# A change to a kernel

A Trainium2 kernel in raw Bass. Each change is traced through the code before it is run; then its result is given, and at the end why.

## The inputs

From the reference program:

~~~python
kernel_name = 'mk_conv_preact_d2_conv_nchw256_r2_f67811'
~~~

The reference program's inputs, by name, type and shape:

~~~text
x: float32 [2, 128, 128, 128]
L0_conv_qkv_w: float32 [384, 128]
L0_conv_qkv_b: float32 [384]
L0_conv_proj_w: float32 [128, 128]
L0_conv_proj_b: float32 [128]
L0_conv_bias_table: float32 [961, 8]
L1_conv_value_proj_w: float32 [128, 128]
L1_conv_value_proj_b: float32 [128]
L1_conv_offset_mask_w: float32 [216, 128]
L1_conv_offset_mask_b: float32 [216]
L1_conv_output_proj_w: float32 [128, 128]
L1_conv_output_proj_b: float32 [128]
~~~

## The kernel

This version passes the check below. Parts that the changes do not touch are left out, as marked.

~~~python
from contextlib import ExitStack
import concourse.bass as bass
from concourse import mybir
ALU = mybir.AluOpType
ACT = mybir.ActivationFunctionType
AX = mybir.AxisListType
F32 = mybir.dt.float32
BF16 = mybir.dt.bfloat16
I32 = mybir.dt.int32
U32 = mybir.dt.uint32
U16 = mybir.dt.uint16
B, C, H, W = 2, 128, 128, 128
PIX = H * W
P = 128
# ... lines 15 to 40 left out
G = 8
CG = C // G
OM = 3 * K2 * G
KG = K2 * G
TAPS = KS + 2
PAD = TAPS // 2
# ... lines 47 to 49 left out
YP = H + 2 * PAD
COLS = 4
GROUPS = W // COLS
LAG = 1
RES_LAG = 2
HALVES = COLS // 2
# ... lines 56 to 59 left out
INFO = 4
LEAD = 7
RING_O = 8
EPOCH = 4
EPOCHS = GROUPS // EPOCH
RING_E = 2
KI = COLS * KG
KE = EPOCH * KI
BLOCK = 16
LINES = EPOCH * COLS
HALF_UP = float(3 << 22)
PAIR = C + CG
# ... lines 72 to 77 stand in the diff
class Spot:
    def __init__(self, q, half, epoch, place):
        self.q, self.half, self.epoch, self.place = q, half, epoch, place
    def on(self, d):
        to = self.place + d
# ... lines 83 to 86 left out
    def has(self, d):
        return not isinstance(self.q, int) or 0 <= self.q + d < GROUPS
def ends_epoch(s, d):
    return (s.place + d) % EPOCH == EPOCH - 1
def first_spot(q):
    return Spot(q, q // 2, q // EPOCH, q % RING_O)
# ... lines 93 to 109 left out
def group_scales(nc, dve, moments, gst, gv, scale, shift, step, s0, part, p0, root, r0):
    nc.vector.tensor_copy(gst[:], moments).then_inc(step, 1)
    dve.wait_ge(step, count(s0 + 1))
    nc.vector.tensor_tensor(gv[:, 3:4], gst[:, 0:1], gst[:, 0:1], ALU.mult).then_inc(step, 1)
    dve.wait_ge(step, count(s0 + 2))
    nc.vector.tensor_tensor(gv[:, 2:3], gst[:, 1:2], gv[:, 3:4], ALU.subtract).then_inc(step, 1)
    dve.wait_ge(step, count(s0 + 3))
    nc.vector.tensor_scalar(gv[:, 0:1], gv[:, 2:3], GN_EPS, None, ALU.add).then_inc(part, 1)
    dve.wait_ge(root, count(r0 + 1))
    dve.wait_ge(part, count(p0 + 1))
    nc.vector.reciprocal(gv[:, 2:3], gv[:, 1:2]).then_inc(step, 1)
    dve.wait_ge(step, count(s0 + 4))
    nc.vector.tensor_tensor(gv[:, 3:4], gv[:, 2:3], gv[:, 2:3], ALU.mult).then_inc(step, 1)
    dve.wait_ge(step, count(s0 + 5))
    nc.vector.tensor_tensor(gv[:, 3:4], gv[:, 3:4], gv[:, 0:1], ALU.mult).then_inc(step, 1)
    dve.wait_ge(step, count(s0 + 6))
    nc.vector.tensor_scalar(gv[:, 3:4], gv[:, 3:4], -0.5, 1.5, ALU.mult, ALU.add).then_inc(step, 1)
    dve.wait_ge(step, count(s0 + 7))
    nc.vector.tensor_tensor(scale, gv[:, 2:3], gv[:, 3:4], ALU.mult).then_inc(step, 1)
    dve.wait_ge(step, count(s0 + 8))
    nc.vector.tensor_tensor(gv[:, 3:4], gst[:, 0:1], scale, ALU.mult).then_inc(step, 1)
    dve.wait_ge(step, count(s0 + 9))
    nc.vector.tensor_scalar(shift, gv[:, 3:4], -1.0, None, ALU.mult).then_inc(part, 1)
def sample_info(nc, pool, table, scratch, done):
    same, col = [0, KS], [1, KS]
    for i, (pattern, base, mult) in enumerate((([col, same, [0, G]], -1, 0), ([same, col, [0, G]], -1, 1),
                                               ([same, same, [1, G]], (PAD * YP + PAD) * G, 0),
                                               ([same, same, [1, G]], 0, G))):
        nc.gpsimd.iota(scratch[:, i, :], pattern=pattern, base=base, channel_multiplier=mult).then_inc(done, 1)
    pool.wait_ge(done, count(INFO))
    nc.gpsimd.tensor_copy(table.rearrange("p j i -> p i j"), scratch[:]).then_inc(done, 1)
    pool.wait_ge(done, count(INFO + 1))
    nc.gpsimd.tensor_scalar(table[:, :, 0:2], table[:, :, 0:2], -0.5, None, ALU.add).then_inc(done, 1)
class Fixed:
    def __init__(self, nc, ctx):
        def sb(name, shape, dt=F32):
            return ctx.enter_context(nc.sbuf_tensor(name, shape, dt))
# ... lines 147 to 161 left out
        self.far_at = sb("far_at", [P, RING_E, 2, 9], I32)
        self.pix_at = sb("pix_at", [P, 1])
        self.line_at = sb("line_at", [P, 1])
        self.row_at = sb("row_at", [P, 1])
        self.first_at = sb("first_at", [P, EPOCHS, 2])
        self.sum_at = sb("sum_at", [P, B * EPOCHS])
def fixed_tiles(nc, pool, fixed, scratch, consts):
# ... lines 169 to 172 left out
    nc.gpsimd.memset(fixed.far_at[:].rearrange("p e i n -> p (e i n)"), 0).then_inc(consts, 1)
# ... lines 174 to 182 left out
    pix, line, index = fixed.pix_at[:], fixed.line_at[:], fixed.row_at[:]
# ... lines 184 to 225 left out
def attention(nc, x, w_qkv, b_qkv, bv_row, rel_rev, attended, rel_rows, parts_dram, info_out, far_sums, vals, fixed, late_weights,
              b_om):
    with ExitStack() as ctx:
        def sb(name, shape, dt=F32):
            return ctx.enter_context(nc.sbuf_tensor(name, shape, dt))
        counted = []
        def sem(name):
            counted.append(ctx.enter_context(nc.semaphore(name)))
            return counted[-1]
# ... lines 235 to 263 left out
        on = sb("on", [P, 4, 2, C])
# ... lines 265 to 324 left out
        pool_passed = sem("pool_passed")
# ... lines 326 to 500 left out
        def _(pe):
# ... lines 502 to 535 left out
            def turn(p, n):
# ... lines 537 to 680 left out
        def _(dve):
# ... lines 682 to 727 left out
            def norm(win, w, par, k):
# ... lines 729 to 734 left out
                for half in range(2):
                    nc.vector.tensor_tensor(on[:, 2 * par + w, half, :].rearrange("p (h c) -> p h c", h=NH),
                                            x_view[:, half, :, 0:HD],
                                            rsum[:, half * NH:(half + 1) * NH].unsqueeze(2)
                                            .to_broadcast([P, NH, HD]), ALU.mult).then_inc(norm_done, 1)
# ... lines 740 to 777 left out
def deformable(nc, x, attended, fixed, vals, off_out, key_out, info_out, far_sums, out):
    with ExitStack() as ctx:
        def sb(name, shape, dt=F32):
            return ctx.enter_context(nc.sbuf_tensor(name, shape, dt))
        counted = []
        def sem(name):
            counted.append(ctx.enter_context(nc.semaphore(name)))
            return counted[-1]
# ... lines 786 to 788 left out
        keytab, far_at, row_at, first_at, sum_at = fixed.keytab, fixed.far_at, fixed.row_at, fixed.first_at, fixed.sum_at
# ... lines 790 to 800 left out
        off = sb("off", [P, RING_O, COLS, KG, 3])
        hat = sb("hat", [P, 3, COLS, 2 * KG])
        size = sb("size", [P, COLS, 2 * KG])
        reach = sb("reach", [P, COLS, KG])
# ... lines 805 to 808 left out
        far = sb("far", [P, RING_E, 8])
        at8 = sb("at8", [P, 8])
        least = sb("least", [P, RING_E])
# ... lines 812 to 842 stand in the diff
        key_left = sb("key_left", [1, KI], I32)
        om_ps = ctx.enter_context(nc.psum_tensor("om_ps", [P, 2, 512], F32))
        sum_ps = ctx.enter_context(nc.psum_tensor("sum_ps", [P, 2, COLS * H], F32))
        wt_ps = ctx.enter_context(nc.psum_tensor("wt_ps", [P, HALVES, 512], F32))
# ... lines 847 to 854 left out
        x1_ready = sem("x1_ready")
        g_step = sem("g_step")
        g_sum = sem("g_sum")
# ... lines 858 to 864 stand in the diff
        v_in = [sem("v_in0"), sem("v_in1")]
        xn_ready = sem("dxn_ready")
        om_done = sem("om_done")
        off_ready = sem("off_ready")
        dist_ready = sem("dist_ready")
        det_step = sem("det_step")
# ... lines 871 to 874 left out
        key_ready = sem("key_ready")
# ... lines 876 to 879 left out
        cnt_ready = sem("cnt_ready")
# ... lines 881 to 885 left out
        far_done = sem("far_done")
# ... lines 887 to 892 left out
        sp_passed = sem("d_sp_passed")
        pool_passed = sem("d_pool_passed")
        dve_passed = sem("d_dve_passed")
# ... lines 896 to 904 stand in the diff
        X_IN = 4
        lines = x1[:].rearrange("p (y x) -> p y x", x=W)
        NA = H // COLS
        LOADS = ((W + AHEAD_V + 1) // 2, (W + AHEAD_V) // 2)
# ... lines 909 to 931 left out
        def _(sp):
            start_counts(sp, counted)
            sp.sem_inc(off_stored, 16 * RING_O)
            for b in range(B):
# ... lines 936 to 940 left out
                def load_lines(image, a):
                    n, earlier = a % X_IN, image * (NA // X_IN) + a // X_IN
                    sp.wait_ge(x_in[n], count(16 * earlier))
                    sp.dma_start(x1[:, a * (COLS * W):(a + 1) * (COLS * W)],
                                 at(x, image * (C * PIX) + a * (COLS * W), [[PIX, P], [1, COLS * W]])).then_inc(x_in[n], 16)
                def store_lines(s):
# ... lines 947 to 949 left out
                    sp.wait_ge(stored[s.place % 2], count(16 * (b * (GROUPS // 2) + s.half)))
                    if not isinstance(s.q, int):
                        sp.sem_inc(sp_passed, 1)
                    sp.dma_start(at(out, b * (C * PIX) + s.q * (COLS * W), [[PIX, P], [1, COLS * W]]),
                                 x1[:, bass.ds(s.q * (COLS * W), COLS * W)]) \
                      .then_inc(stored[s.place % 2], 16)
                def next_lines(s):
                    sp.wait_ge(stored[s.place % 2], count(16 * (b * (GROUPS // 2) + s.half + 1)))
# ... lines 958 to 983 left out
                def store_offsets(s):
# ... lines 985 to 987 left out
                    sp.wait_ge(far_done, count(b * EPOCHS + s.epoch + 1))
                    sp.sem_inc(sp_passed, 1)
                    sp.wait_ge(off_stored, count(16 * (n + RING_O)))
                    sp.dma_start(at(off_out[s.epoch_slot()], s.place % EPOCH * (COLS * W * KG * 3),
                                    [[KG * 3, P], [W * KG * 3, COLS], [1, KG * 3]]),
# ... lines 993 to 999 stand in the diff
                    if not isinstance(s.q, int):
                        sp.sem_inc(sp_passed, 1)
                    sp.dma_start(at(key_out[s.epoch_slot()], s.place % EPOCH * (COLS * W * KG), [[KG, P], [W * KG, COLS], [1, KG]]),
                                 found[:, par]).then_inc(found_out[par], 16)
                def load_keys(s):
                    n = b * EPOCHS + s.epoch
                    for par in range(2):
                        sp.wait_ge(found_out[par], count(16 * (b * (GROUPS // 2) + EPOCH // 2 * (s.epoch + 1))))
                        if not isinstance(s.q, int):
                            sp.sem_inc(sp_passed, 1)
                    sp.wait_ge(far_done, count(n + 1))
# ... lines 1011 to 1017 left out
                def load_far(s):
                    par = s.place % 2
                    sp.wait_ge(far_done, count(b * EPOCHS + s.epoch + 1 + RING_E))
# ... lines 1021 to 1026 left out
                def store_values(v, slot, turn):
                    sp.wait_ge(vrow_ready, count(b * GROUPS + v + 2))
                    sp.dma_start(at(vals, ((PAD + v * COLS) * YP + PAD) * C,
                                    [[C, P], [YP * C, COLS], [1, C]]), vrow[:, slot]).then_inc(vrow_out[slot], 16)
# ... lines 1031 to 1036 left out
                    if isinstance(v, int) and V_FIRST - ATTS <= v < V_FIRST:
                        n = v - V_FIRST + ATTS
                        if n == 0:
                            for first in range(2):
                                sp.wait_ge(vrow_out[first], count(b * (4 * GROUPS) + 16))
                        load_column(n, n, b * LOADS[n % 2] + n // 2)
                each_step(sp, store_values)
                for slot in range(VROWS):
                    sp.wait_ge(vrow_out[slot], count((b + 1) * (4 * GROUPS)))
# ... lines 1046 to 1048 left out
                def columns(s):
                    for r in range(COLS):
                        n = COLS * s.q + r
                        sp.wait_ge(prod_ready, count(2 * (b * W + n)))
# ... lines 1053 to 1068 left out
                if b + 1 < B:
                    sp.wait_ge(prod_ready, count(2 * (b + 1) * W))
                    for a in range(ATTS):
                        sp.dma_start(att[:, a], at(attended, ((b + 1) * NA + a) * (COLS * W * C),
                                                   [[C, P], [W * C, COLS], [1, C]])).then_inc(att_in[a], 16)
                for q in range(GROUPS - RES_LAG - 1, GROUPS):
                    store_lines(first_spot(q))
                if b + 1 < B:
                    for q in range(GROUPS - RES_LAG - 2, GROUPS):
                        next_lines(first_spot(q))
            for par in range(2):
                sp.wait_ge(stored[par], count(16 * B * (GROUPS // 2)))
# ... lines 1081 to 1086 stand in the diff
                        pool.wait_ge(x_in[n], count(16 * (b * (NA // X_IN) + i + 1)))
                        pool.sem_inc(pool_passed, 1)
                        rows = lines[:, bass.ds((X_IN * i + n) * COLS, COLS), :]
                        nc.gpsimd.tensor_tensor(rows, rows, bproj_sb[:].unsqueeze(1).to_broadcast([P, COLS, W]),
                                                ALU.add).then_inc(b_added, 1)
                pool.wait_ge(g_sq, count(2 * b + 2))
                pool.sem_inc(pool_passed, 1)
                def normalise(v):
# ... lines 1095 to 1110 stand in the diff
                    ins.then_inc(far_step, 1)
                def settle():
                    pool.wait_ge(far_step, steps[0])
                def then(ins):
                    step(ins)
                    settle()
                def restart():
                    steps[0] = 0
                    pool.sem_clear(far_step)
                def gather(dst, src, index, signal, offset=0):
                    pool.indirect_dma_start(out=dst, out_offset=None, in_=src,
                                            in_offset=bass.IndirectOffsetOnAxis(ap=index.bitcast(U32), axis=0),
                                            element_offset=offset).then_inc(signal, 16)
                table = vals.rearrange("x y (g c) -> (x y g) c", c=CG)
# ... lines 1125 to 1167 stand in the diff
                        restart()
                        then(nc.gpsimd.tensor_copy(some_keys[:], keys[:, slot, bass.ds(u * KI, KI)]))
                        then(nc.gpsimd.tensor_scalar(rest[:], some_keys[:], least[:, slot:slot + 1], None, ALU.is_lt))
                        then(nc.gpsimd.tensor_tensor(some_keys[:], some_keys[:], rest[:], ALU.mult))
                        then(nc.gpsimd.tensor_reduce(key_sum[:], some_keys[:], AX.C, ALU.add))
                        then(nc.gpsimd.tensor_copy(key_left[:], key_sum[:]))
                        with pool.Fori(0, KI) as j:
                            left = pool.value_load(key_left[0:1, bass.ds(j, 1)], min_val=0, max_val=P * KE)
# ... lines 1176 to 1215 stand in the diff
            pe.sem_inc(v_done, 1)
            pe.sem_inc(sum_done, 2 * 2)
            pe.sem_inc(t_done, RING_F)
            with pe.Fori(0, B) as b:
                with pe.Fori(0, NA // ATTS) as i:
                    for place in range(ATTS):
                        a = b * NA + ATTS * i + place
                        pe.wait_ge(att_in[place], count(16 * (b * (NA // ATTS) + i + 1)))
# ... lines 1224 to 1230 left out
                def offsets(q, src):
                    n = b * GROUPS + q
                    if not isinstance(q, int) or q >= AHEAD_OFF:
                        pe.wait_ge(xn_ready, count(b * (GROUPS - AHEAD_OFF) + q - AHEAD_OFF + 1))
# ... lines 1235 to 1241 left out
                    mm.then_inc(om_done, 1)
                def weights(q, half):
                    n = b * GROUPS + q
                    pe.wait_ge(tt_ready, count(n + 1))
                    if not isinstance(q, int) or q > 0:
                        pe.wait_ge(prod_ready, count(2 * (b * W + COLS * q + 2 * half + 2 - COLS)))
                    nc.tensor.matmul(wt_ps[:, half, 0:2 * TAP_W], bom_ones[:], no_col[:].to_broadcast([P, 2 * TAP_W]),
                                     start=True, stop=False)
                    acc = wt_ps[:, half, 0:2 * TAP_W].rearrange("p (r a k) -> p r a k", r=2, a=TAPS)
                    for jx in range(3):
                        for jy in range(3):
                            mm = nc.tensor.matmul(acc[:, :, jx:jx + KS, jy * G:(jy + KS) * G], ident[:],
                                                  tt[:, jx, jy, 2 * half:2 * half + 2].rearrange(
                                                      "p r (a k) -> p r a k", a=KS),
                                                  start=False, stop=(jx + jy == 4))
                    mm.then_inc(wt_ready, 1)
# ... lines 1258 to 1275 left out
                def turn(s):
# ... lines 1277 to 1282 left out
                def project(s):
                    n = b * GROUPS + s.q
                    pe.wait_ge(ssum_ready, count(n + 2))
                    pe.wait_ge(res_ready, count(n))
                    nc.tensor.matmul(out_ps[:], wout_sb[:], ssum[:, s.place % RING_S], start=True, stop=True) \
# ... lines 1288 to 1294 stand in the diff
                    taps(s.q, par, 1)
                    if s.has(LEAD - 1) and ends_epoch(s, LEAD - 1):
                        count_far(s.on(LEAD - 1).epoch)
                    if s.has(1):
                        weights(s.on(1).q, 0)
                    taps(s.q, par, 2)
                    if s.has(-LAG):
                        turn(s.on(-LAG))
                    if s.has(LEAD + 1):
                        offsets(s.on(LEAD + 1).q, xn[:, (s.place + LEAD + 1) % 2])
# ... lines 1305 to 1314 stand in the diff
                                              start=True, stop=True)
                    mm.then_inc(v_done, 1)
                    if isinstance(v, int):
                        if v < AHEAD_OFF:
                            offsets(v, xv[:, slot])
# ... lines 1320 to 1326 stand in the diff
                for q in range(GROUPS - 2 * LAG, GROUPS):
                    project(first_spot(q))
        @block.scalar
        def _(act):
            act.sem_inc(ssum_ready, 1)
            with act.Fori(0, B) as b:
# ... lines 1333 to 1335 left out
                def normalise(q, par, older):
                    act.wait_ge(om_done, count(older))
# ... lines 1338 to 1345 left out
                def read_offsets(s):
                    n = b * GROUPS + s.q
                    act.wait_ge(om_done, count(n + 1))
                    act.wait_ge(off_stored, count(16 * (n + 1)))
                    act.sem_inc(act_passed, 1)
# ... lines 1351 to 1357 stand in the diff
                    if 0 in steps:
                        act.wait_ge(tt_ready, count(n))
                    for j in [j for j in steps if j < 3]:
                        nc.scalar.activation(xy(hat[:, j]), xy_off(s), ACT.Abs,
# ... lines 1362 to 1366 left out
                def read_sums(q, place):
# ... lines 1368 to 1371 left out
                    nc.scalar.copy(ssum[:, place], sum_ps[:, place % 2]).then_inc(ssum_ready, 1)
                def group(s):
                    if s.has(LEAD):
                        read_offsets(s.on(LEAD))
                    if s.has(LEAD + 1):
                        normalise(s.on(LEAD + 1).q, (s.place + LEAD + 1) % 2, b * GROUPS + s.q + LEAD)
                    if s.has(2):
                        hats(s.on(2))
# ... lines 1380 to 1386 stand in the diff
                                act.wait_ge(om_done, count(b * GROUPS + AHEAD_OFF))
                            elif v - XVS < AHEAD_OFF:
                                act.wait_ge(om_done, count(b * GROUPS + v - XVS + 1))
                        src = lines[:, v * COLS:(v + 1) * COLS, :] if isinstance(v, int) else \
                            lines[:, bass.ds(v * COLS, COLS), :]
                        nc.scalar.activation(xv[:, slot], src, ACT.Identity, bias=gn[:, 1:2],
                                             scale=gn[:, 0:1]).then_inc(vn_ready[0], 1)
# ... lines 1394 to 1405 left out
        def _(dve):
# ... lines 1407 to 1409 left out
            with dve.Fori(0, B) as b:
                with dve.Fori(0, NA // 2) as i:
                    for par in range(2):
# ... lines 1413 to 1417 left out
                        nc.vector.tensor_tensor(rows, sum_ps[:, par], rows, ALU.add).then_inc(a_read, 1)
# ... lines 1419 to 1426 left out
                nc.vector.scalar_tensor_tensor(out=ex[:, 1:2], in0=mv[:, 0:1], scalar=mv[:, 0:1], in1=mv[:, 1:2],
                                               op0=ALU.mult, op1=ALU.add).then_inc(g_step, 1)
# ... lines 1429 to 1431 left out
                def find_far(s):
                    n = b * GROUPS + s.q
                    u, par = s.place % EPOCH, s.place % 2
# ... lines 1435 to 1444 stand in the diff
                        op0=ALU.is_gt, op1=ALU.mult).then_inc(det_step, 1)
                def flags(s):
                    n, slot = b * EPOCHS + s.epoch, s.epoch_slot()
# ... lines 1448 to 1453 left out
                    nc.vector.tensor_scalar(far[:, slot], top[:], 0.5, None, ALU.is_gt).then_inc(key_ready, 1)
                    nc.vector.tensor_copy(least[:, slot:slot + 1], top[:, 7:8]).then_inc(key_ready, 1)
                    nc.vector.tensor_scalar(at8[:], top[:], 1.0, 1.0, ALU.max, ALU.subtract).then_inc(key_ready, 1)
                    dve.wait_ge(key_ready, count(5 * n + 3))
                    nc.vector.tensor_copy(far_at[:, slot, 0, 0:8], at8[:]).then_inc(key_ready, 1)
                    nc.vector.tensor_scalar(far_at[:, slot, 1, 0:8], at8[:], row_at[:, 0:1], None, ALU.add) \
                      .then_inc(key_ready, 1)
                def read_counts(s):
# ... lines 1462 to 1465 left out
                    nc.vector.tensor_reduce(total[:], some[:], AX.X, ALU.add).then_inc(cnt_step, 1)
                    dve.wait_ge(cnt_step, count(2 * n + 2))
                    dve.wait_ge(key_ready, count(5 * n + 5))
                    nc.vector.tensor_copy(rounds[:, slot:slot + 1], total[:]).then_inc(cnt_ready, 1)
                def tap_terms(s):
# ... lines 1471 to 1478 stand in the diff
                    for jx in range(3):
                        ins = nc.vector.tensor_tensor(tt[:, jx], hat[:, jx, :, 0:KG].unsqueeze(1)
                                                      .to_broadcast([P, 3, COLS, KG]), my[:], ALU.mult)
                    ins.then_inc(tt_ready, 1)
                def products(q, par, r):
# ... lines 1484 to 1488 left out
                    held = tap_pieces(par if r >= 2 else 1 - par, (r + 2) % COLS)[0][1]
                    for piece, (first, last) in enumerate(tap_pieces(par, r)):
                        dve.wait_ge(sum_done, count(2 * n + (1 if last <= held else 2)))
                        at, wide = (slot + first) % RING, last - first
                        nc.vector.tensor_tensor(
# ... lines 1494 to 1496 left out
                            .unsqueeze(2).to_broadcast([P, wide * TAPS * G, CG]), ALU.mult).then_inc(prod_ready, 1)
                def result(q):
# ... lines 1499 to 1502 left out
                    nc.vector.scalar_tensor_tensor(out=dst, in0=out_ps[:].rearrange("p (r y) -> p r y", y=H),
                                                   scalar=bout_sb[:, 0:1], in1=dst, op0=ALU.add,
                                                   op1=ALU.add).then_inc(res_ready, 1)
                def group(s):
                    par = s.place % 2
                    ended = s.has(LEAD - 1) and ends_epoch(s, LEAD - 1)
                    products(s.q, par, 0)
                    if ended:
                        flags(s.on(LEAD - 1))
# ... lines 1512 to 1518 stand in the diff
                        read_counts(s.on(LEAD - 1))
                    if s.has(-RES_LAG):
                        result(s.on(-RES_LAG).q)
                    products(s.q, par, 3)
                def value(v, slot, turn):
                    if isinstance(v, int) and 0 <= v - 2 < LEAD:
                        find_far(first_spot(v - 2))
                    dve.wait_ge(v_done, count(b * GROUPS + v + 2))
                    dve.wait_ge(vrow_out[slot], count(b * (4 * GROUPS) + 16 * turn))
                    nc.vector.tensor_tensor(vrow[:, slot], sum_ps[:, slot % 2].rearrange("p (r c) -> p r c", c=C),
# ... lines 1529 to 1541 stand in the diff
def program(nc, x, w_qkv, b_qkv, bv, rel, w_proj, b_proj, w_value, b_value, w_om, b_om, w_out, b_out, out):
    attended = nc.dram_tensor("attended", (B, H, W, C), F32, kind="Internal").ap()
    rel_rows = nc.dram_tensor("rel_rows", (WS, NH * REL * WS), F32, kind="Internal").ap()
    parts_dram = nc.dram_tensor("parts_dram", (2, P, 3 * 2 * 2 * NT), BF16, kind="Internal").ap()
    vals = nc.dram_tensor("vals", (XP, YP, C), F32, kind="Internal").ap()
    off_out = [nc.dram_tensor(f"off_out{n}", (P * KE, 3), F32, kind="Internal").ap() for n in range(RING_E)]
    key_out = [nc.dram_tensor(f"key_out{n}", (P * KE,), F32, kind="Internal").ap() for n in range(RING_E)]
    info_out = nc.dram_tensor("info_out", (KE, INFO), F32, kind="Internal").ap()
# ... lines 1550 to 1559 left out
def kernel(x, L0_conv_qkv_w, L0_conv_qkv_b, L0_conv_proj_w, L0_conv_proj_b, L0_conv_bias_table,
# ... lines 1561 to 1587 left out
    ins = {n: nc.dram_tensor(n, a.shape, F32, kind="ExternalInput").ap() for n, a in arrays.items()}
# ... lines 1589 to 1592 left out
~~~

## The check

Each version is built for the chip and then run in the instruction-level simulator with its race detector on. The run must end, and the outputs must be finite and agree with the reference within bounds. A version can fail by a data race, a semaphore race, a deadlock, NaN or inf, wrong values, a read of memory that it has not written, or a refusal by the build. The simulator fills memory that was never written with NaN and refuses most reads of bytes that still belong to an earlier tile. The race detector takes semaphore waits and drains, with what follows from them, as order. Queue order serves between TensorE's matmuls and transposes, except in the row-tile case below; on another engine it does not order a compute instruction's write after an earlier compute instruction's read, whatever the distance. It also counts as data races, when nothing orders them, two engines on one PSUM bank and 32-partition quadrant, reads included; two matmuls from different row tiles of one tiling mode into one bank and quadrant; and two Pool instructions in which different Q7 cores both read or both write the same 16 partitions, the cores being counted from each operand's start partition. A wait on an engine's compute instruction covers its earlier compute instructions. Most reads of SBUF or PSUM bytes last written under another tensor's name are refused, padding included.

## Change 1, to the kernel above

~~~diff
--- before.py
+++ after.py
@@ -72,6 +72,8 @@
 VROWS = 4
 XVS = 4
 V_FIRST, V_LAST = 12, 24
+V_ACT = V_FIRST // 2 + GROUPS - V_FIRST
+ROUNDS = 8
 AHEAD_OFF = LEAD + 1
 def count(n):
     return max(n, 0) + 1 if isinstance(n, int) else n + 1
@@ -812,31 +814,36 @@
         some = sb("some", [1, 8])
         total = sb("total", [1, 1])
         rounds = sb("rounds", [1, RING_E], I32)
-        mf = sb("mf", [P, RING_O, COLS, KG])
         my = sb("my", [P, 3, COLS, KG])
         tt = sb("tt", [P, 3, 3, COLS, KG])
         prod = sb("prod", [P, 2, TAPS, TAPS * C])
         ssum = sb("ssum", [P, RING_S, COLS * H])
         fsum = sb("fsum", [P, RING_F, COLS, C])
         xv = prod[:, 0].rearrange("p t c -> p (t c)")[:, 0:XVS * COLS * H].rearrange("p (s r y) -> p s r y", s=XVS, r=COLS)
-        pos = sb("pos", [P, 2], I32)
         is_far = sb("is_far", [P, 1])
-        o_sel = sb("o_sel", [P, 3])
-        i_sel = sb("i_sel", [P, INFO])
-        loc = sb("loc", [P, 2])
-        low = sb("low", [P, 2])
-        side = sb("side", [P, 3, 2])
+        rest_at = sb("rest_at", [P, 2], I32)
+        rest_atf = sb("rest_atf", [P, 1])
+        o_sel = sb("o_sel", [P, ROUNDS, 3])
+        i_sel = sb("i_sel", [P, ROUNDS, INFO])
+        loc = sb("loc", [P, ROUNDS, 2])
+        low = sb("low", [P, ROUNDS, 2])
+        centre = sb("centre", [P, ROUNDS, 2])
+        side = sb("side", [P, 3, ROUNDS, 2])
+        edge = sb("edge", [P, 2, ROUNDS, 2])
         first_e = sb("first_e", [P, 2])
         sum_e = sb("sum_e", [P, 1])
-        wm = sb("wm", [P, 1])
-        wy = sb("wy", [P, 2])
-        w4 = sb("w4", [P, 2, 2])
-        idxf = sb("idxf", [P, 1])
-        idx = sb("idx", [P, 1], I32)
+        wm = sb("wm", [P, ROUNDS])
+        wy = sb("wy", [P, ROUNDS, 2])
+        w4 = sb("w4", [P, ROUNDS, 2, 2])
+        held = sb("held", [P, ROUNDS, 2, 2])
+        idxf = sb("idxf", [P, 2, ROUNDS])
+        idx = sb("idx", [P, ROUNDS + 1], I32)
+        sidx = sb("sidx", [P, ROUNDS], I32)
+        idx1 = sb("idx1", [P, 1], I32)
+        sidx1 = sb("sidx1", [P, 1], I32)
         gath = sb("gath", [P, 2, PAIR])
         gsum = sb("gsum", [P, 2, 2, CG])
         gval = sb("gval", [P, CG])
-        sidx = sb("sidx", [P, 1], I32)
         some_keys = sb("some_keys", [P, KI])
         rest = sb("d_rest", [P, KI])
         key_sum = sb("key_sum", [1, KI])
@@ -858,7 +865,6 @@
         g_root = sem("g_root")
         g_sq = sem("g_sq")
         vn_ready = [sem("vn_ready0"), sem("vn_ready1")]
-        vn_late = sem("vn_late")
         v_done = sem("dv_done")
         vrow_ready = sem("vrow_ready")
         vrow_out = [sem(f"vrow_out{n}") for n in range(VROWS)]
@@ -896,9 +902,10 @@
         act_passed = sem("d_act_passed")
         far_step = ctx.enter_context(nc.semaphore("far_step"))
         gathered = ctx.enter_context(nc.semaphore("gathered"))
-        fetched = ctx.enter_context(nc.semaphore("fetched"))
+        fetched = [ctx.enter_context(nc.semaphore(f"fetched{par}")) for par in range(2)]
         scattered = ctx.enter_context(nc.semaphore("scattered"))
         off_stored = sem("off_stored")
+        no_index = sem("no_index")
         block = ctx.enter_context(nc.Block())
         x_chan = x.rearrange("b c h w -> b c (h w)")
         out_chan = out.rearrange("b c h w -> b c (h w)")
@@ -993,7 +1000,7 @@
                                  off[:, s.place].rearrange("p r k t -> p r (k t)")).then_inc(off_stored, 16)
                 def store_found(s):
                     n, par = b * GROUPS + s.q, s.place % 2
-                    sp.wait_ge(det_step, count(3 * n + 3))
+                    sp.wait_ge(det_step, count(2 * n + 2))
                     if not isinstance(s.q, int):
                         sp.sem_inc(sp_passed, 1)
                     sp.wait_ge(found_out[par], count(16 * (b * (GROUPS // 2) + s.half)))
@@ -1081,6 +1088,8 @@
         @block.gpsimd
         def _(pool):
             pool.sem_inc(far_done, RING_E)
+            nc.gpsimd.memset(idx[:], 0).then_inc(no_index, 1)
+            pool.wait_ge(no_index, count(1))
             with pool.Fori(0, B) as b:
                 with pool.Fori(0, NA // X_IN) as i:
                     for n in range(X_IN):
@@ -1095,16 +1104,12 @@
                     if v >= XVS:
                         pool.wait_ge(v_done, count(b * GROUPS + v - XVS + 2))
                         pool.sem_inc(pool_passed, 1)
-                        if v - XVS < AHEAD_OFF:
-                            pool.wait_ge(om_done, count(b * GROUPS + v - XVS + 1))
-                            pool.sem_inc(pool_passed, 1)
+                        pool.wait_ge(om_done, count(b * GROUPS + v - XVS + 1))
+                        pool.sem_inc(pool_passed, 1)
                     nc.gpsimd.tensor_scalar(xv[:, v % XVS], lines[:, v * COLS:(v + 1) * COLS, :], gn[:, 0:1], gn[:, 1:2],
-                                            ALU.mult, ALU.add).then_inc(vn_ready[1] if v < V_LAST else vn_late, 1)
-                for v in (*range(1, V_LAST, 2), *range(V_LAST, GROUPS)):
+                                            ALU.mult, ALU.add).then_inc(vn_ready[1], 1)
+                for v in range(1, V_FIRST, 2):
                     normalise(v)
-                for slot in range(VROWS):
-                    pool.wait_ge(vrow_out[slot], count((b + 1) * (4 * GROUPS)))
-                    pool.sem_inc(pool_passed, 1)
                 steps, off_now = [0], [None]
                 def step(ins):
                     steps[0] += 1
@@ -1125,43 +1130,62 @@
                 def clear(s):
                     pool.dma_reset(range(s.num, s.num + 1))
                     pool.sem_clear(s)
-                def look_up():
-                    gather(i_sel[:], info_out, pos[:, 0:1], fetched)
-                    gather(o_sel[:], off_now[0], pos[:, 1:2], fetched)
+                def look_up(t, info_at, off_at):
+                    gather(i_sel[:, t, :], info_out, info_at, fetched[t % 2])
+                    gather(o_sel[:, t, :], off_now[0], off_at, fetched[t % 2])
                 def epoch_base(e):
                     step(nc.gpsimd.tensor_copy(first_e[:].unsqueeze(1), first_at[:, bass.ds(e, 1), :]))
                     then(nc.gpsimd.tensor_copy(sum_e[:], sum_at[:, bass.ds(b * EPOCHS + e, 1)]))
-                def far_round(flagged, look_ahead):
-                    pool.wait_ge(fetched, 32)
-                    clear(fetched)
-                    step(nc.gpsimd.tensor_tensor(wm[:], o_sel[:, 2:3], flagged, ALU.mult))
-                    then(nc.gpsimd.tensor_tensor(loc[:], o_sel[:, 0:2], i_sel[:, 0:2], ALU.add))
-                    then(nc.gpsimd.tensor_tensor(loc[:], loc[:], first_e[:], ALU.add))
-                    then(nc.gpsimd.tensor_scalar(loc[:], loc[:], -1.5, W - 0.5, ALU.max, ALU.min))
-                    then(nc.gpsimd.tensor_scalar(low[:], loc[:], HALF_UP, HALF_UP, ALU.add, ALU.subtract))
-                    then(nc.gpsimd.tensor_scalar(idxf[:], low[:, 0:1], float(YP * G), i_sel[:, 2:3], ALU.mult, ALU.add))
-                    then(nc.gpsimd.tensor_scalar(idx[:], low[:, 1:2], float(G), idxf[:, 0:1], ALU.mult, ALU.add))
+                def corner_weights(n, flagged):
+                    step(nc.gpsimd.tensor_tensor(wm[:, 0:n], o_sel[:, 0:n, 2], flagged, ALU.mult))
+                    step(nc.gpsimd.tensor_scalar(sidx[:, 0:n], i_sel[:, 0:n, 3], sum_e[:, 0:1], None, ALU.add))
+                    then(nc.gpsimd.tensor_tensor(centre[:, 0:n], i_sel[:, 0:n, 0:2],
+                                                 first_e[:].unsqueeze(1).to_broadcast([P, n, 2]), ALU.add))
+                    then(nc.gpsimd.tensor_tensor(loc[:, 0:n], o_sel[:, 0:n, 0:2], centre[:, 0:n], ALU.add))
+                    then(nc.gpsimd.tensor_scalar(loc[:, 0:n], loc[:, 0:n], -1.5, W - 0.5, ALU.max, ALU.min))
+                    then(nc.gpsimd.tensor_scalar(low[:, 0:n], loc[:, 0:n], HALF_UP, HALF_UP, ALU.add, ALU.subtract))
+                    step(nc.gpsimd.tensor_scalar(idxf[:, 0, 0:n], low[:, 0:n, 0], float(YP * G), None, ALU.mult))
+                    step(nc.gpsimd.tensor_scalar(idxf[:, 1, 0:n], low[:, 0:n, 1], float(G), None, ALU.mult))
+                    step(nc.gpsimd.tensor_tensor(side[:, 2, 0:n], loc[:, 0:n], low[:, 0:n], ALU.subtract))
+                    then(nc.gpsimd.tensor_tensor(centre[:, 0:n], low[:, 0:n], centre[:, 0:n], ALU.subtract))
+                    step(nc.gpsimd.tensor_tensor(idxf[:, 0, 0:n], idxf[:, 0, 0:n], idxf[:, 1, 0:n], ALU.add))
+                    step(nc.gpsimd.tensor_scalar(side[:, 1, 0:n], side[:, 2, 0:n], 0.5, None, ALU.add))
+                    step(nc.gpsimd.tensor_scalar(side[:, 0, 0:n], side[:, 2, 0:n], -1.0, 0.5, ALU.mult, ALU.add))
+                    step(nc.gpsimd.tensor_scalar(edge[:, 0, 0:n], centre[:, 0:n], -0.5, None, ALU.add))
+                    then(nc.gpsimd.tensor_scalar(edge[:, 1, 0:n], centre[:, 0:n], 0.5, None, ALU.add))
+                    step(nc.gpsimd.tensor_tensor(idxf[:, 1, 0:n], idxf[:, 0, 0:n], i_sel[:, 0:n, 2], ALU.add))
+                    step(nc.gpsimd.tensor_tensor(wy[:, 0:n].rearrange("p n d -> p d n"),
+                                                 side[:, 0:2, 0:n, 1],
+                                                 wm[:, 0:n].unsqueeze(1).to_broadcast([P, 2, n]), ALU.mult))
+                    then(nc.gpsimd.tensor_tensor(edge[:, :, 0:n], edge[:, :, 0:n], edge[:, :, 0:n], ALU.mult))
+                    step(nc.gpsimd.tensor_copy(idx[:, 0:n], idxf[:, 1, 0:n]))
+                    then(nc.gpsimd.tensor_scalar(edge[:, :, 0:n], edge[:, :, 0:n], 1.5625, None, ALU.is_lt))
+                    for c in range(2):
+                        step(nc.gpsimd.tensor_tensor(w4[:, 0:n, c], side[:, c, 0:n, 0].unsqueeze(2).to_broadcast([P, n, 2]),
+                                                     wy[:, 0:n], ALU.mult))
+                        step(nc.gpsimd.tensor_tensor(held[:, 0:n, c].rearrange("p n d -> p d n"), edge[:, :, 0:n, 1],
+                                                     edge[:, c, 0:n, 0].unsqueeze(1).to_broadcast([P, 2, n]), ALU.mult))
+                    settle()
+                    then(nc.gpsimd.tensor_scalar(held[:, 0:n], held[:, 0:n], -1.0, 1.0, ALU.mult, ALU.add))
+                    then(nc.gpsimd.tensor_tensor(w4[:, 0:n], w4[:, 0:n], held[:, 0:n], ALU.mult))
+                def gather_corners(index):
+                    then(nc.gpsimd.tensor_copy(idx1[:], index))
                     for dx in range(2):
-                        gather(gath[:, dx, :], table, idx[:], gathered, dx * YP * C)
-                    then(nc.gpsimd.tensor_tensor(side[:, 2], loc[:], low[:], ALU.subtract))
-                    step(nc.gpsimd.tensor_scalar(side[:, 1], side[:, 2], 0.5, None, ALU.add))
-                    then(nc.gpsimd.tensor_scalar(side[:, 0], side[:, 2], -1.0, 0.5, ALU.mult, ALU.add))
-                    then(nc.gpsimd.tensor_scalar(wy[:], side[:, 0:2, 1], wm[:, 0:1], None, ALU.mult))
-                    then(nc.gpsimd.tensor_tensor(w4[:], side[:, 0:2, 0].unsqueeze(2).to_broadcast([P, 2, 2]),
-                                                 wy[:].unsqueeze(1).to_broadcast([P, 2, 2]), ALU.mult))
-                    pool.wait_ge(scattered, 16)
-                    clear(scattered)
-                    then(nc.gpsimd.tensor_scalar(sidx[:], i_sel[:, 3:4], sum_e[:, 0:1], None, ALU.add))
-                    look_ahead()
+                        gather(gath[:, dx, :], table, idx1[:], gathered, dx * YP * C)
+                def far_round(weights, place, look_ahead):
                     pool.wait_ge(gathered, 32)
                     clear(gathered)
                     corners = bass.AP(gath[:].tensor, gath[:].offset, [gath[:].ap[0], [PAIR, 2], [C, 2], [1, CG]])
-                    then(nc.gpsimd.tensor_tensor(gsum[:], corners, w4[:].unsqueeze(3).to_broadcast([P, 2, 2, CG]),
+                    then(nc.gpsimd.tensor_tensor(gsum[:], corners, weights.unsqueeze(3).to_broadcast([P, 2, 2, CG]),
                                                  ALU.mult))
+                    look_ahead()
                     then(nc.gpsimd.tensor_tensor(gsum[:, 0], gsum[:, 0], gsum[:, 1], ALU.add))
+                    pool.wait_ge(scattered, 16)
+                    clear(scattered)
+                    step(nc.gpsimd.tensor_copy(sidx1[:], place))
                     then(nc.gpsimd.tensor_tensor(gval[:], gsum[:, 0, 0], gsum[:, 0, 1], ALU.add))
                     pool.indirect_dma_start(out=far_sums,
-                                            out_offset=bass.IndirectOffsetOnAxis(ap=sidx[:].bitcast(U32), axis=0),
+                                            out_offset=bass.IndirectOffsetOnAxis(ap=sidx1[:].bitcast(U32), axis=0),
                                             in_=gval[:], in_offset=None, compute_op=ALU.add).then_inc(scattered, 16)
                 def far_rest(e, slot):
                     with pool.Fori(0, EPOCH) as u:
@@ -1176,40 +1200,64 @@
                             with pool.If(left > 0):
                                 restart()
                                 then(nc.gpsimd.tensor_copy(is_far[:], some_keys[:, bass.ds(j, 1)]))
-                                then(nc.gpsimd.tensor_scalar(idxf[:], is_far[:], 1.0, 1.0, ALU.max, ALU.subtract))
+                                then(nc.gpsimd.tensor_scalar(rest_atf[:], is_far[:], 1.0, 1.0, ALU.max, ALU.subtract))
                                 step(nc.gpsimd.tensor_scalar(is_far[:], is_far[:], 0.5, None, ALU.is_gt))
-                                step(nc.gpsimd.tensor_copy(pos[:, 0:1], idxf[:]))
-                                then(nc.gpsimd.tensor_scalar(pos[:, 1:2], idxf[:], row_at[:, 0:1], None, ALU.add))
-                                look_up()
-                                far_round(is_far[:], lambda: None)
-                with pool.Fori(0, EPOCHS // RING_E) as i:
+                                step(nc.gpsimd.tensor_copy(rest_at[:, 0:1], rest_atf[:]))
+                                then(nc.gpsimd.tensor_scalar(rest_at[:, 1:2], rest_atf[:], row_at[:, 0:1], None, ALU.add))
+                                look_up(0, rest_at[:, 0:1], rest_at[:, 1:2])
+                                pool.wait_ge(fetched[0], 32)
+                                clear(fetched[0])
+                                corner_weights(1, is_far[:])
+                                gather_corners(idx[:, 0:1])
+                                far_round(w4[:, 0], sidx[:, 0:1], lambda: None)
+                def prepare(e, slot):
+                    n = b * EPOCHS + e
+                    pool.wait_ge(key_ready, count(5 * n + 5))
+                    pool.sem_inc(pool_passed, 1)
+                    pool.wait_ge(off_stored, count(16 * (b * GROUPS + EPOCH * (e + 1) + RING_O)))
+                    pool.sem_inc(pool_passed, 1)
+                    off_now[0] = off_out[slot]
+                    restart()
+                    epoch_base(e)
+                    for t in range(ROUNDS):
+                        if t >= 2:
+                            pool.wait_ge(fetched[t % 2], 32 * (t // 2))
+                        look_up(t, far_at[:, slot, 0, t:t + 1], far_at[:, slot, 1, t:t + 1])
+                    for par in range(2):
+                        pool.wait_ge(fetched[par], 32 * (ROUNDS // 2))
+                        clear(fetched[par])
+                    corner_weights(ROUNDS, far[:, slot, 0:ROUNDS])
+                def far_list(e, slot):
+                    pool.wait_ge(cnt_ready, count(b * EPOCHS + e + 1))
+                    pool.sem_inc(pool_passed, 1)
+                    n_rounds = pool.value_load(rounds[0:1, slot:slot + 1], min_val=0, max_val=8)
+                    with pool.If(n_rounds > 0):
+                        off_now[0] = off_out[slot]
+                        restart()
+                        gather_corners(idx[:, 0:1])
+                        pool.sem_inc(scattered, 16)
+                        with pool.Fori(0, n_rounds) as t:
+                            restart()
+                            far_round(w4[:, bass.ds(t, 1)].rearrange("p n c d -> p (n c) d"), sidx[:, bass.ds(t, 1)],
+                                      lambda: gather_corners(idx[:, bass.ds(t + 1, 1)]))
+                        pool.wait_ge(gathered, 32)
+                        clear(gathered)
+                        with pool.If(n_rounds > 7):
+                            far_rest(e, slot)
+                        pool.wait_ge(scattered, 16)
+                        clear(scattered)
+                    pool.sem_inc(far_done, 1)
+                prepare(0, 0)
+                for slot in range(VROWS):
+                    pool.wait_ge(vrow_out[slot], count((b + 1) * (4 * GROUPS)))
+                    pool.sem_inc(pool_passed, 1)
+                with pool.Fori(0, EPOCHS // RING_E - 1) as i:
                     for slot in range(RING_E):
-                        e = RING_E * i + slot
-                        pool.wait_ge(cnt_ready, count(b * EPOCHS + e + 1))
-                        pool.sem_inc(pool_passed, 1)
-                        n_rounds = pool.value_load(rounds[0:1, slot:slot + 1], min_val=0, max_val=8)
-                        with pool.If(n_rounds > 0):
-                            pool.wait_ge(off_stored, count(16 * (b * GROUPS + EPOCH * (e + 1) + RING_O)))
-                            pool.sem_inc(pool_passed, 1)
-                            off_now[0] = off_out[slot]
-                            restart()
-                            epoch_base(e)
-                            then(nc.gpsimd.tensor_copy(pos[:], far_at[:, slot, :, 0]))
-                            look_up()
-                            pool.sem_inc(scattered, 16)
-                            with pool.Fori(0, n_rounds) as t:
-                                restart()
-                                def look_ahead():
-                                    then(nc.gpsimd.tensor_copy(pos[:].unsqueeze(2), far_at[:, slot, :, bass.ds(t + 1, 1)]))
-                                    look_up()
-                                far_round(far[:, slot, bass.ds(t, 1)], look_ahead)
-                            pool.wait_ge(fetched, 32)
-                            clear(fetched)
-                            with pool.If(n_rounds > 7):
-                                far_rest(e, slot)
-                            pool.wait_ge(scattered, 16)
-                            clear(scattered)
-                        pool.sem_inc(far_done, 1)
+                        far_list(RING_E * i + slot, slot)
+                        prepare(RING_E * i + slot + 1, (slot + 1) % RING_E)
+                far_list(EPOCHS - RING_E, 0)
+                prepare(EPOCHS - 1, 1)
+                far_list(EPOCHS - 1, 1)
         @block.tensor
         def _(pe):
             pe.sem_inc(a_done, ATTS - 1)
@@ -1288,7 +1336,8 @@
                       .then_inc(out_done, 1)
                 def group(s):
                     par = s.place % 2
-                    weights(s.q, 1)
+                    if not isinstance(s.q, int) or s.q > 0:
+                        weights(s.q, 1)
                     taps(s.q, par, 0)
                     if s.has(-2 * LAG):
                         project(s.on(-2 * LAG))
@@ -1305,10 +1354,10 @@
                     taps(s.q, par, 3)
                 def value(v, slot, turn):
                     par = slot % 2
-                    if isinstance(v, int) and v >= V_LAST:
-                        pe.wait_ge(vn_late, count(b * (GROUPS - V_LAST) + v - V_LAST + 1))
+                    if isinstance(v, int) and v < V_FIRST:
+                        pe.wait_ge(vn_ready[par], count(b * (V_FIRST // 2 if par else V_ACT) + v // 2 + 1))
                     else:
-                        pe.wait_ge(vn_ready[par], count(b * (V_LAST // 2) + turn * (VROWS // 2) + slot // 2 + 1))
+                        pe.wait_ge(vn_ready[0], count(b * V_ACT + V_FIRST // 2 + v - V_FIRST + 1))
                     pe.wait_ge(vrow_ready, count(b * GROUPS + v))
                     for r in range(COLS):
                         mm = nc.tensor.matmul(sum_ps[:, par, r * C:(r + 1) * C], xv[:, slot, r, :], wvalue_sb[:],
@@ -1320,7 +1369,8 @@
                         if v == V_LAST:
                             count_far(0)
                         if v == V_LAST:
-                            weights(0, 0)
+                            for half in range(HALVES):
+                                weights(0, half)
                 each_step(pe, value)
                 each_group(pe, group)
                 turn(first_spot(GROUPS - 1))
@@ -1351,7 +1401,7 @@
                     nc.scalar.copy(off[:, s.place].rearrange("p (h r) k t -> p h (r k t)", h=HALVES),
                                    om_ps[:, :, 0:2 * OM]).then_inc(off_ready, 1)
                     act.wait_ge(off_ready, count(n + 1))
-                    act.wait_ge(det_step, count(3 * n))
+                    act.wait_ge(det_step, count(2 * n))
                     nc.scalar.activation(xy(size[:]), xy_off(s), ACT.Abs).then_inc(size_ready, 1)
                 def hats(s, steps=range(6)):
                     n = b * GROUPS + s.q
@@ -1380,7 +1430,7 @@
                     if s.has(-LAG):
                         read_sums(s.on(-LAG).q, (s.place - LAG) % RING_S)
                 def value(v, slot, turn):
-                    if slot % 2 == 0 and (not isinstance(v, int) or v < V_LAST):
+                    if slot % 2 == 0 or not isinstance(v, int) or v >= V_FIRST:
                         if not isinstance(v, int) or v >= XVS:
                             act.wait_ge(v_done, count(b * GROUPS + v - XVS + 2))
                             if not isinstance(v, int):
@@ -1435,10 +1485,7 @@
                     dve.wait_ge(size_ready, count(n + 1))
                     dve.wait_ge(found_out[par], count(16 * (b * (GROUPS // 2) + s.half)))
                     nc.vector.tensor_tensor(reach[:], size[:, :, 0:KG], size[:, :, KG:], ALU.max).then_inc(det_step, 1)
-                    dve.wait_ge(det_step, count(3 * n + 1))
-                    nc.vector.scalar_tensor_tensor(out=mf[:, s.place], in0=reach[:], scalar=1.0,
-                                                   in1=off[:, s.place, :, :, 2],
-                                                   op0=ALU.is_le, op1=ALU.mult).then_inc(det_step, 1)
+                    dve.wait_ge(det_step, count(2 * n + 1))
                     nc.vector.scalar_tensor_tensor(
                         out=found[:, par], in0=reach[:], scalar=1.0,
                         in1=keytab[:, u * KI:(u + 1) * KI].rearrange("p (r k) -> p r k", k=KG),
@@ -1471,8 +1518,7 @@
                     n = b * GROUPS + s.q
                     c = b * (NORM + STEPS * GROUPS) + NORM + STEPS * s.q
                     dve.wait_ge(hat_ready, count(3 * n + 3))
-                    dve.wait_ge(det_step, count(3 * n + 2))
-                    nc.vector.tensor_tensor(my[:], hat[:, :, :, KG:], mf[:, s.place].unsqueeze(1)
+                    nc.vector.tensor_tensor(my[:], hat[:, :, :, KG:], off[:, s.place, :, :, 2].unsqueeze(1)
                                             .to_broadcast([P, 3, COLS, KG]), ALU.mult).then_inc(coef_step, 1)
                     dve.wait_ge(coef_step, count(c + 1))
                     dve.wait_ge(wt_ready, count(2 * n))
@@ -1512,7 +1558,7 @@
                     if s.has(LEAD):
                         find_far(s.on(LEAD))
                     products(s.q, par, 1)
-                    if s.has(1):
+                    if s.has(1) and (not isinstance(s.q, int) or s.q > 0):
                         tap_terms(s.on(1))
                     products(s.q, par, 2)
                     if ended:
@@ -1529,13 +1575,14 @@
                                             bvalue_sb[:].unsqueeze(1).to_broadcast([P, COLS, C]),
                                             ALU.add).then_inc(vrow_ready, 1)
                     if isinstance(v, int):
-                        if v == 2 * EPOCH - 1:
+                        if v == V_FIRST - 2:
                             flags(first_spot(EPOCH - 1))
                         if v == V_LAST + 1:
                             read_counts(first_spot(0))
                         if v == V_FIRST - 1:
                             tap_terms(first_spot(0))
                 each_step(dve, value)
+                tap_terms(first_spot(1))
                 each_group(dve, group)
                 for q in range(GROUPS - RES_LAG, GROUPS):
                     result(q)
~~~

### Trace

1. Hunks in order.
- Constants: `V_ACT = 6 + 32 - 12 = 26`, `ROUNDS = 8`.
- Buffers: `mf` and `pos` go; `o_sel`, `i_sel`, `loc`, `low`, `side`, `wm`, `wy`, `w4`, `idxf`, `idx`, `sidx` widen; `centre`, `edge`, `held`, `idx1`, `sidx1`, `rest_at`, `rest_atf` are new.
- Semaphores: `vn_late` goes, `fetched` becomes two, `no_index` is new; `det_step` drops from 3 to 2 per group.
- Pool: normalises only odd v below 12; far work splits into `prepare` and `far_list`.
- PE: `weights(0, 1)` moves to v == 24; new `vn_ready` counts.
- ACT: normalises all v from 12.
- DVE: no `mf`; `my` reads `off`; `flags` moves from v == 7 to v == 10; `tap_terms(1)` precedes the groups.

2. Space. `mf` was 8 * 4 * 72 * 4 = 9216 bytes per partition. The new arrays add under 2 KiB. The total shrinks.

3. `no_index`. `sem` puts it in `counted`, and `start_counts(sp, counted)` goes over that list; its body is left out, but `count(1)` is 2, as with every counted semaphore. The memset gives the other increment. `idx` has 9 columns; the look-ahead at t = 7 copies `idx[:, 8]`, which holds the memset zero. It is written memory and a legal row.

4. `vn_ready`. Pool gives `vn_ready[1]` for v = 1, 3, ..., 11, six per image. PE at v = 11, b = 0 waits for `count(0 + 5 + 1)`, the sixth. ACT gives `vn_ready[0]` for 0, 2, ..., 10 and 12..31: 6 + 20 = 26. PE at v = 12 waits for the seventh, at v = 31 for 6 + 19 + 1 = 26. Image 1 starts at 26 and 6. The counts agree.

5. Does ACT overwrite an `xv` slot too early, now that Pool filled slots 1 and 3? ACT at v = 13 waits `v_done` through v = 9, so PE has read Pool's 9. For a register v it also waits `count(b * GROUPS + AHEAD_OFF)` on `om_done`, covering `offsets(7)`. Pool's v reaches 11, and 11 - 4 = 7 is below `AHEAD_OFF` = 8, so the unconditional `om_done` wait asks for an existing increment.

6. `det_step`. Group n raises it to 2n + 2; `found` waits 2n + 1, `store_found` 2n + 2, ACT `count(2*n)` before `size`. Reuse of `reach`: `find_far(n)` waits `size_ready`, and ACT posted that after `det_step` 2n, so the previous reader is done. Left-out lines of `flags` may name `det_step`; nothing printed shows it.

7. `tap_terms` lost its wait on `det_step`. Is `my` still protected from the previous `tt` reads? ACT's `hats(n)` waits `tt_ready` `count(n)`, raised by the last of those reads, and DVE waits `hat_ready` 3n + 3. That chain orders the write. The same chain orders ACT's write of `off` before DVE's new read.

8. Is `off[:, place]` overwritten while `my` reads it? ACT's group q writes group q + 7 into the place of q - 1. ACT's group q - 1 ran `hats(q + 1)` after `tt_ready` q + 1, which covers `tap_terms(q - 1)`. Ordered. The ring of 8 holds at the start also: group 0 writes place 7.

9. `weights(0, 1)` at v == 24 waits `tt_ready` n + 1, given at DVE v = 11. In image 1 that increment follows all products of image 0, so `wt_ps` half 1 is no longer being read. PE group 0 skips it. `tap_terms(1)` after `each_step` waits `wt_ready` 2, both halves, before overwriting `tt`, and DVE's group 0 skips it. Group calls `hats(s.on(2))` from 2 on, so `hats(1)` is issued earlier in ACT; those lines are left out. `weights(1, 0)` still waits `prod_ready` 4.

10. `flags` at v == 10: later than before, so the keys already had to arrive by 7. `prepare(0, 0)` waits `key_ready` 5n + 5, which counts the five printed increments. `off_stored` of epoch 0 needs `far_done` 1, met by the initial `RING_E`. No cycle with Pool.

11. Run of epochs. The loop has 8 / 2 - 1 = 3 trips: lists 0..5 and prepares 1..6; then list 6, prepare 7, list 7. `prepare(e + 1)` needs stores that wait for `far_done` of list e - 1, already given. `flags(e + 2)` reuses list e's slot; `load_keys` waits for its `far_done`, after `prepare(e)` settled. No hang follows.

12. `fetched`. Two gathers give 32 per look-up. t = 2 waits 32 on parity 0, t = 3 32 on parity 1, t = 6 96; the end waits 128 and clears. Only one look-up per semaphore is in flight, matching the Trainium skill's DMA page on sharing a semaphore between in-flight DMAs.

13. `corner_weights`, since the GPSIMD page says consecutive Pool instructions are no barrier. Pass: `wm`, `sidx`, `centre`, settled; `loc`; `loc`; `low`; then `idxf` 0 and 1, `side` 2, `centre`, settled; the next group reads only those. `idxf[:, 1]` is rewritten after its reader settled; `idx` is copied after that. `w4` and `held` settle before their product. Each `restart` follows a settled step.

14. `far_round`. `gath` is reread by the look-ahead gather only after `gsum` settled; `idx1` is rewritten after `gathered` reached 32. `sidx1` and `gval` follow `scattered`. The extra last gather is drained before `far_rest`, which reuses column 0 of `idx`, `w4` and `sidx` when the list is finished. `prepare` set `first_e` and `sum_e` for the same epoch.

15. Values. `centre` becomes low minus centre, an integer plus 0.5; `edge` 0 is that integer k, `edge` 1 is k + 1, and square below 1.5625 means -1..1. Offset 1.5: k = 1, the corner at 1 is held by hat +1 with 0.5, the one at 2 is gathered. Offset -1.5: k = -2, -1 is held. Unmasked hats supply exactly the held corners. Where `loc` is clamped, the weighted corners lie in the border, at -1 or W; whether the border of `vals` is zero is set in left-out lines.

16. Shapes: `side[:, 0:2, 0:n, 1]` and the rearranged `wy` are both [P, 2, n]; `weights.unsqueeze(3)` is [P, 2, 2, CG]. All are SBUF operands starting at partition 0, legal on Pool.

17. The riskiest new access is DVE's late read of `off`; `act.wait_ge(tt_ready, count(n))` closes it. The remaining doubt sits in left-out lines. The forecast is that the version passes.

Verdict before the run: it passes the check (chance of passing: 77 in 100).

### Result

The version passed the check. It also gave the right result on a Trainium2 chip.

## Why change 1 passed

A near version failed with a semaphore race:

~~~text
SemaphoreRace: Pool (I-10257) waits for semaphore $216 fetched >= 32, which can be met by Pool (I-10245) (incremented it to 16), Pool (I-10248) (incremented it to 32) and also by Pool (I-10251) (incremented it to 48), Pool (I-10254) (incremented it to 64): on hardware the wait may pass after either.
~~~

From that version to this one:

~~~diff
--- before.py
+++ after.py
@@ -903,5 +903,5 @@
         far_step = ctx.enter_context(nc.semaphore("far_step"))
         gathered = ctx.enter_context(nc.semaphore("gathered"))
-        fetched = ctx.enter_context(nc.semaphore("fetched"))
+        fetched = [ctx.enter_context(nc.semaphore(f"fetched{par}")) for par in range(2)]
         scattered = ctx.enter_context(nc.semaphore("scattered"))
         off_stored = sem("off_stored")
@@ -1132,6 +1132,6 @@
                     pool.sem_clear(s)
                 def look_up(t, info_at, off_at):
-                    gather(i_sel[:, t, :], info_out, info_at, fetched)
-                    gather(o_sel[:, t, :], off_now[0], off_at, fetched)
+                    gather(i_sel[:, t, :], info_out, info_at, fetched[t % 2])
+                    gather(o_sel[:, t, :], off_now[0], off_at, fetched[t % 2])
                 def epoch_base(e):
                     step(nc.gpsimd.tensor_copy(first_e[:].unsqueeze(1), first_at[:, bass.ds(e, 1), :]))
@@ -1206,6 +1206,6 @@
                                 then(nc.gpsimd.tensor_scalar(rest_at[:, 1:2], rest_atf[:], row_at[:, 0:1], None, ALU.add))
                                 look_up(0, rest_at[:, 0:1], rest_at[:, 1:2])
-                                pool.wait_ge(fetched, 32)
-                                clear(fetched)
+                                pool.wait_ge(fetched[0], 32)
+                                clear(fetched[0])
                                 corner_weights(1, is_far[:])
                                 gather_corners(idx[:, 0:1])
@@ -1222,8 +1222,9 @@
                     for t in range(ROUNDS):
                         if t >= 2:
-                            pool.wait_ge(fetched, 32 * (t - 1))
+                            pool.wait_ge(fetched[t % 2], 32 * (t // 2))
                         look_up(t, far_at[:, slot, 0, t:t + 1], far_at[:, slot, 1, t:t + 1])
-                    pool.wait_ge(fetched, 32 * ROUNDS)
-                    clear(fetched)
+                    for par in range(2):
+                        pool.wait_ge(fetched[par], 32 * (ROUNDS // 2))
+                        clear(fetched[par])
                     corner_weights(ROUNDS, far[:, slot, 0:ROUNDS])
                 def far_list(e, slot):
~~~

The easiest place to break is `prepare`, which keeps two look-ups in flight, each of two gathers worth 16. In the near version all four gathers increment one `fetched`. At t = 2 the wait is `32 * (t - 1)` = 32, while look-ups 0 and 1 can bring the semaphore to 64.

The message shows this: the wait for 32 can be met by I-10245 and I-10248, and also by I-10251 and I-10254. A count of 32 therefore does not prove that look-up 0 landed.

The message decides the case, and the Trainium skill's DMA page states the same rule: one semaphore per in-flight slot, because a later DMA's completions can fill an earlier one's count.

Here `look_up` signals `fetched[t % 2]`, and `pool.wait_ge(fetched[t % 2], 32 * (t // 2))` stands before the next look-up of that parity. At t = 2, 32 is everything issued so far on parity 0. At t = 7, 96 is everything issued on parity 1. At the end, 32 * 4 = 128 per parity is waited for before `clear`. Each wait asks for the whole total then issued on its semaphore, so no other increments can meet it. In `far_rest` one look-up on `fetched[0]` is waited for at 32 and cleared. The near version on a chip: not run.

The trace in hindsight. The forecast was right. Step 12 decided it: it ran 32, 32, 96 and 128 and saw that each semaphore has one look-up in flight. Step 17 ranked the late read of `off` as the riskiest access, while the near version's run points to the `fetched` waits, which step 12 had closed. Step 14 is false in "`gath` is reread by the look-ahead gather": that gather writes `gath`; the order it claims is right. Step 16 gives `weights.unsqueeze(3)` the shape [P, 2, 2, CG], which it has only after `to_broadcast`; the operand's shape is right. Steps 6, 9 and 15 left open `flags`' waits, the place of `hats(1)` and the zero border of `vals`. The pass shows no fault from these in the checked run.

To carry over. When a change puts several DMAs in flight ahead of a partial wait, compare the waited value with the total already issued on that semaphore. If more has been issued than is waited for, and the further increments are not ordered after the ones that the wait counts, give the in-flight slots separate semaphores.
